# Earlier fetch of the Q/K projection weights and context tiles in the attention phase, into two-slot buffers

A Trainium2 kernel in raw Bass, reviewed for correctness before it was run.

## The reference

~~~python
import numpy as np
import jax
import jax.numpy as jnp
def _softmax(x, axis=-1):
    return jax.nn.softmax(x, axis=axis)
def _gelu(x):
    return jax.nn.gelu(x, approximate=True)
def _silu(x):
    return jax.nn.silu(x)
def _sigmoid(x):
    return jax.nn.sigmoid(x)
def _layernorm(x, axis=-1, eps=1e-05):
    m = jnp.mean(x, axis=axis, keepdims=True)
    v = jnp.var(x, axis=axis, keepdims=True)
    return (x - m) / jnp.sqrt(v + eps)
def _scatter_add(tgt, idx, src, axis=0):
    return tgt.at[idx].add(src)
def _segment_sum(src, seg, n):
    return jax.ops.segment_sum(src, seg, n)
kernel_name = 'mk_xattn_ffn_d2_seqx_r4_1a0239'
def setup_inputs(seed: int=0):
    np.random.seed(seed)
    _w = jnp.asarray
    def _rec_inputs():
        import jax
        import jax.numpy as jnp
        _rk = jax.random.key(seed)
        x = 7.22e-05 + 1 * jax.random.normal(jax.random.fold_in(_rk, 1), (8, 512, 256), jnp.float32)
        _lenS = 512 - jax.random.randint(jax.random.fold_in(_rk, 7), (8,), 0, max(1, 512 // 4) + 1, jnp.int32)
        _lenS2 = 512 - jax.random.randint(jax.random.fold_in(_rk, 8), (8,), 0, max(1, 512 // 4) + 1, jnp.int32)
        _ctx_1024P = jax.random.normal(jax.random.fold_in(_rk, 11), (8, 16, 256), jnp.float32)
        _ctx_1024c = jax.random.dirichlet(jax.random.fold_in(_rk, 511), 0.3 * jnp.ones((16,), jnp.float32), (8, 512))
        _ctx_1024t = jnp.einsum('bsk,bkd->bsd', _ctx_1024c, _ctx_1024P)
        _ctx_1024t = _ctx_1024t * jax.lax.rsqrt(jnp.mean(jnp.square(_ctx_1024t)) + 1e-12) * 0.953939
        ctx_1024 = 4.13588e-05 + 0.999923 * (_ctx_1024t + 0.3 * jax.random.normal(jax.random.fold_in(_rk, 611), (8, 512, 256), jnp.float32))
        _validS = jnp.arange(512)[None, :] < _lenS[:, None]
        _validS2 = jnp.arange(512)[None, :] < _lenS2[:, None]
        _causal = jnp.tril(jnp.ones((512, 512), dtype=bool))
        mask_1x1xSxS2_if1 = jnp.where(jnp.ones((1, 1, 512, 512), dtype=bool), 1, 0).astype(jnp.int32)
        return (x, ctx_1024, mask_1x1xSxS2_if1)
    x, ctx_1024, mask_1x1xSxS2_if1 = _rec_inputs()
    def _L0_xattn_setup():
        import jax, jax.numpy as jnp
        import numpy as np
        D_MODEL = 256
        N_HEAD = 16
        D_K = D_MODEL // N_HEAD
        NEG = -1000000000.0
        key = jax.random.key(seed)
        ks = jax.random.split(key, 12)
        B, S = (4, 512)
        scale = 1.0 / np.sqrt(D_MODEL)
        inp = {'q': jax.random.normal(ks[0], (B, S, D_MODEL), jnp.float32), 'k': jax.random.normal(ks[1], (B, S, D_MODEL), jnp.float32), 'v': jax.random.normal(ks[2], (B, S, D_MODEL), jnp.float32), 'mask': jnp.ones((1, 1, S, S), jnp.int32), 'w_Q': jax.random.normal(ks[3], (D_MODEL, D_MODEL), jnp.float32) * scale, 'b_Q': jnp.zeros((D_MODEL,), jnp.float32), 'w_K': jax.random.normal(ks[4], (D_MODEL, D_MODEL), jnp.float32) * scale, 'b_K': jnp.zeros((D_MODEL,), jnp.float32), 'w_V': jax.random.normal(ks[5], (D_MODEL, D_MODEL), jnp.float32) * scale, 'b_V': jnp.zeros((D_MODEL,), jnp.float32), 'w_O': jax.random.normal(ks[6], (D_MODEL, D_MODEL), jnp.float32) * scale, 'b_O': jnp.zeros((D_MODEL,), jnp.float32)}
        return inp
    _L0_xattn_all = _L0_xattn_setup()
    _L0_xattn_in = {k: v for k, v in _L0_xattn_all.items() if k in ('w_Q', 'b_Q', 'w_K', 'b_K', 'w_V', 'b_V', 'w_O', 'b_O')}
    del _L0_xattn_all
    def _L0_ffn_setup():
        import jax, jax.numpy as jnp
        import numpy as np
        IN_F, OUT_F, BLOCK, NBLK = (256, 1024, 64, 16)
        TOPK = NBLK // 4
        key = jax.random.key(seed)
        ks = jax.random.split(key, 7)
        s = 1.0 / np.sqrt(IN_F)
        s2 = 1.0 / np.sqrt(OUT_F)
        return {'x': jax.random.normal(ks[0], (4, 1024, IN_F), jnp.float32), 'router_w': jax.random.uniform(ks[1], (NBLK, IN_F), jnp.float32, -s, s), 'router_b': jax.random.uniform(ks[2], (NBLK,), jnp.float32, -s, s), 'w1': jax.random.uniform(ks[3], (OUT_F, IN_F), jnp.float32, -s, s), 'b1': jax.random.uniform(ks[4], (OUT_F,), jnp.float32, -s, s), 'w2': jax.random.uniform(ks[5], (IN_F, OUT_F), jnp.float32, -s2, s2), 'b2': jax.random.uniform(ks[6], (IN_F,), jnp.float32, -s2, s2)}
    _L0_ffn_all = _L0_ffn_setup()
    _L0_ffn_in = {k: v for k, v in _L0_ffn_all.items() if k in ('router_w', 'router_b', 'w1', 'b1', 'w2', 'b2')}
    del _L0_ffn_all
    def _L1_xattn_setup():
        import jax, jax.numpy as jnp
        import numpy as np
        B, T, D, H = (2, 512, 256, 16)
        DH = D // H
        key = jax.random.key(seed)
        ks = jax.random.split(key, 11)
        s = 1.0 / np.sqrt(D)
        return {'q': jax.random.normal(ks[0], (B, T, D), jnp.float32), 'k': jax.random.normal(ks[1], (B, T, D), jnp.float32), 'v': jax.random.normal(ks[2], (B, T, D), jnp.float32), 'wq_w': jax.random.normal(ks[3], (D, D), jnp.float32) * s, 'wq_b': jnp.zeros((D,), jnp.float32), 'wk_w': jax.random.normal(ks[4], (D, D), jnp.float32) * s, 'wk_b': jnp.zeros((D,), jnp.float32), 'wv_w': jax.random.normal(ks[5], (D, D), jnp.float32) * s, 'wv_b': jnp.zeros((D,), jnp.float32), 'wo_w': jax.random.normal(ks[6], (D, D), jnp.float32) * s, 'wo_b': jnp.zeros((D,), jnp.float32)}
    _L1_xattn_all = _L1_xattn_setup()
    _L1_xattn_in = {k: v for k, v in _L1_xattn_all.items() if k in ('wq_w', 'wq_b', 'wk_w', 'wk_b', 'wv_w', 'wv_b', 'wo_w', 'wo_b')}
    del _L1_xattn_all
    def _L1_ffn_setup():
        import jax, jax.numpy as jnp
        import numpy as np
        N_EMBD = 256
        N_STATE = 1024
        key = jax.random.key(seed)
        k_x, k_w1, k_b1, k_w2, k_b2 = jax.random.split(key, 5)
        x = jax.random.normal(k_x, (4, 512, N_EMBD), dtype=jnp.float32)
        w1 = jax.random.normal(k_w1, (N_EMBD, N_STATE), dtype=jnp.float32) * (1.0 / np.sqrt(N_EMBD))
        b1 = jax.random.normal(k_b1, (N_STATE,), dtype=jnp.float32) * 0.02
        w2 = jax.random.normal(k_w2, (N_STATE, N_EMBD), dtype=jnp.float32) * (1.0 / np.sqrt(N_STATE))
        b2 = jax.random.normal(k_b2, (N_EMBD,), dtype=jnp.float32) * 0.02
        return {'x': x, 'w1': w1, 'b1': b1, 'w2': w2, 'b2': b2}
    _L1_ffn_all = _L1_ffn_setup()
    _L1_ffn_in = {k: v for k, v in _L1_ffn_all.items() if k in ('w1', 'b1', 'w2', 'b2')}
    del _L1_ffn_all
    return {'x': x, 'ctx_1024': ctx_1024, 'mask_1x1xSxS2_if1': mask_1x1xSxS2_if1, 'L0_xattn_w_Q': _L0_xattn_in['w_Q'], 'L0_xattn_b_Q': _L0_xattn_in['b_Q'], 'L0_xattn_w_K': _L0_xattn_in['w_K'], 'L0_xattn_b_K': _L0_xattn_in['b_K'], 'L0_xattn_w_V': _L0_xattn_in['w_V'], 'L0_xattn_b_V': _L0_xattn_in['b_V'], 'L0_xattn_w_O': _L0_xattn_in['w_O'], 'L0_xattn_b_O': _L0_xattn_in['b_O'], 'L0_ffn_router_w': _L0_ffn_in['router_w'], 'L0_ffn_router_b': _L0_ffn_in['router_b'], 'L0_ffn_w1': _L0_ffn_in['w1'], 'L0_ffn_b1': _L0_ffn_in['b1'], 'L0_ffn_w2': _L0_ffn_in['w2'], 'L0_ffn_b2': _L0_ffn_in['b2'], 'L1_xattn_wq_w': _L1_xattn_in['wq_w'], 'L1_xattn_wq_b': _L1_xattn_in['wq_b'], 'L1_xattn_wk_w': _L1_xattn_in['wk_w'], 'L1_xattn_wk_b': _L1_xattn_in['wk_b'], 'L1_xattn_wv_w': _L1_xattn_in['wv_w'], 'L1_xattn_wv_b': _L1_xattn_in['wv_b'], 'L1_xattn_wo_w': _L1_xattn_in['wo_w'], 'L1_xattn_wo_b': _L1_xattn_in['wo_b'], 'L1_ffn_w1': _L1_ffn_in['w1'], 'L1_ffn_b1': _L1_ffn_in['b1'], 'L1_ffn_w2': _L1_ffn_in['w2'], 'L1_ffn_b2': _L1_ffn_in['b2']}
def reference(x, ctx_1024, mask_1x1xSxS2_if1, L0_xattn_w_Q, L0_xattn_b_Q, L0_xattn_w_K, L0_xattn_b_K, L0_xattn_w_V, L0_xattn_b_V, L0_xattn_w_O, L0_xattn_b_O, L0_ffn_router_w, L0_ffn_router_b, L0_ffn_w1, L0_ffn_b1, L0_ffn_w2, L0_ffn_b2, L1_xattn_wq_w, L1_xattn_wq_b, L1_xattn_wk_w, L1_xattn_wk_b, L1_xattn_wv_w, L1_xattn_wv_b, L1_xattn_wo_w, L1_xattn_wo_b, L1_ffn_w1, L1_ffn_b1, L1_ffn_w2, L1_ffn_b2):
    import jax
    import jax.numpy as jnp
    def _L0_xattn_ref(q, k, v, mask, w_Q, b_Q, w_K, b_K, w_V, b_V, w_O, b_O):
        import jax, jax.numpy as jnp
        import numpy as np
        D_MODEL = 256
        N_HEAD = 16
        D_K = D_MODEL // N_HEAD
        NEG = -1000000000.0
        B, S, _ = q.shape
        qp = q @ w_Q.T + b_Q
        kp = k @ w_K.T + b_K
        vp = v @ w_V.T + b_V
        qh = qp.reshape(B, S, N_HEAD, D_K).transpose(0, 2, 1, 3)
        kh = kp.reshape(B, S, N_HEAD, D_K).transpose(0, 2, 1, 3)
        vh = vp.reshape(B, S, N_HEAD, D_K).transpose(0, 2, 1, 3)
        scores = jnp.einsum('bhqd,bhkd->bhqk', qh, kh) / jnp.sqrt(jnp.float32(D_K))
        scores = jnp.where(mask == 0, jnp.float32(NEG), scores)
        attn = jax.nn.softmax(scores, axis=-1)
        ctx = jnp.einsum('bhqk,bhkd->bhqd', attn, vh)
        ctx = ctx.transpose(0, 2, 1, 3).reshape(B, S, D_MODEL)
        return ctx @ w_O.T + b_O
    def _L0_ffn_ref(x, router_w, router_b, w1, b1, w2, b2):
        import jax, jax.numpy as jnp
        import numpy as np
        IN_F, OUT_F, BLOCK, NBLK = (256, 1024, 64, 16)
        TOPK = NBLK // 4
        x_shape = x.shape
        xf = x.reshape(-1, IN_F)
        n = xf.shape[0]
        prob = jax.nn.softmax(xf @ router_w.T + router_b, axis=-1)
        _, idx = jax.lax.top_k(prob, TOPK)
        mask = jnp.zeros((n, NBLK), bool).at[jnp.arange(n)[:, None], idx].set(True)
        w1b = w1.reshape(NBLK, BLOCK, IN_F)
        b1b = b1.reshape(NBLK, BLOCK)
        h = jnp.einsum('nd,ibd->nib', xf, w1b) + b1b
        h = jnp.where(mask[:, :, None], h, jnp.zeros((), h.dtype))
        h = jax.nn.relu(h)
        w2b = w2.reshape(IN_F, NBLK, BLOCK)
        y = jnp.einsum('nib,dib->nd', jnp.where(mask[:, :, None], h, 0.0), w2b) + b2
        return y.reshape(x_shape)
    def _L1_xattn_ref(q, k, v, wq_w, wq_b, wk_w, wk_b, wv_w, wv_b, wo_w, wo_b):
        import jax, jax.numpy as jnp
        import numpy as np
        B, T, D, H = (2, 512, 256, 16)
        DH = D // H
        b, t, d = q.shape
        wq = (q @ wq_w.T + wq_b).reshape(b, t, H, DH)
        wk = (k @ wk_w.T + wk_b).reshape(b, t, H, DH)
        wv = (v @ wv_w.T + wv_b).reshape(b, t, H, DH)
        scores = jnp.einsum('bthd,bshd->bhts', wq, wk) / jnp.sqrt(jnp.float32(DH))
        probs = jax.nn.softmax(scores, axis=-1)
        attn = jnp.einsum('bhts,bshd->bthd', probs, wv)
        attn = attn.reshape(b, t, d)
        return attn @ wo_w.T + wo_b
    def _L1_ffn_ref(x, w1, b1, w2, b2):
        import jax, jax.numpy as jnp
        import numpy as np
        N_EMBD = 256
        N_STATE = 1024
        h = jax.nn.gelu(jnp.einsum('bse,eh->bsh', x, w1) + b1, approximate=False)
        return jnp.einsum('bsh,he->bse', h, w2) + b2
    x = x + _L0_xattn_ref(_layernorm(x, axis=-1), ctx_1024, ctx_1024, mask_1x1xSxS2_if1, L0_xattn_w_Q, L0_xattn_b_Q, L0_xattn_w_K, L0_xattn_b_K, L0_xattn_w_V, L0_xattn_b_V, L0_xattn_w_O, L0_xattn_b_O)
    x = x + _L0_ffn_ref(_layernorm(x, axis=-1), L0_ffn_router_w, L0_ffn_router_b, L0_ffn_w1, L0_ffn_b1, L0_ffn_w2, L0_ffn_b2)
    x = x + _L1_xattn_ref(_layernorm(x, axis=-1), ctx_1024, ctx_1024, L1_xattn_wq_w, L1_xattn_wq_b, L1_xattn_wk_w, L1_xattn_wk_b, L1_xattn_wv_w, L1_xattn_wv_b, L1_xattn_wo_w, L1_xattn_wo_b)
    x = x + _L1_ffn_ref(_layernorm(x, axis=-1), L1_ffn_w1, L1_ffn_b1, L1_ffn_w2, L1_ffn_b2)
    return x
_drawn_inputs = setup_inputs
def setup_inputs(seed=0):
    import zlib
    import numpy as np
    out = dict(_drawn_inputs(seed))
    spreads = {'L0_xattn_b_Q': (0.0, 0.415),
     'L0_xattn_b_K': (0.0, 0.8),
     'L0_xattn_b_V': (0.0, 0.1),
     'L0_xattn_b_O': (0.0, 0.1),
     'L1_xattn_wq_b': (0.0, 0.491),
     'L1_xattn_wk_b': (0.0, 0.8),
     'L1_xattn_wv_b': (0.0, 0.1),
     'L1_xattn_wo_b': (0.0, 0.1)}
    factors = {'L0_ffn_router_b': 2.95,
     'L0_ffn_b1': 8.0,
     'L0_ffn_b2': 4.353,
     'L1_ffn_b1': 6.869,
     'L1_ffn_b2': 4.7}
    for name, (base, spread) in spreads.items():
        noise = np.random.default_rng([zlib.crc32(name.encode()), seed]).standard_normal(out[name].shape)
        drawn = base * np.exp(spread * noise) if base else spread * noise
        out[name] = jnp.asarray(drawn.astype(out[name].dtype))
    for name, factor in factors.items():
        out[name] = (out[name] * factor).astype(out[name].dtype)
    return out
~~~

## The kernel before

This version passed the check below.

Parts that the change does not touch are left out, as marked.

~~~python
from contextlib import ExitStack
import concourse.bass as bass
from concourse import mybir
P = 128
F32 = mybir.dt.float32
FR = mybir.dt.float32r
F16 = mybir.dt.float16
BF16 = mybir.dt.bfloat16
I32 = mybir.dt.int32
ALU = mybir.AluOpType
ACT = mybir.ActivationFunctionType
AX_X = mybir.AxisListType.X
H = 16
DH = 16
G = 4
EPS = 1e-5
MASK_BIG = float(2**19)
MAX_SCALE = 16.0
SCORE_ROWS = 112
MAX_ROW = SCORE_ROWS
MAX_SCALE_TWICE = 33632256.0
BLOCK_BIG = 1e30
def need(eng, sem, value, least):
    if least > 0:
        eng.wait_ge(sem, value)
def in_register(eng, value):
    return value if isinstance(value, int) else eng.to_reg(value)
def held(eng, value, most):
    return value if isinstance(value, int) else eng.snap(eng.to_reg(value), donate=True, min_val=0, max_val=most)
def settle(eng, sem, value):
    eng.wait_ge(sem, value)
def stage_steps(n_steps, offsets):
    last = max(offsets) + n_steps
    ramp = max(offsets) + 2
    cuts = sorted({o + n_steps for o in offsets} | {last})
    ranges = [(t, t + 1) for t in range(ramp)]
    at = ramp
    for c in cuts:
        if c - at < 4:
            ranges += [(t, t + 1) for t in range(at, c)]
        elif c > at:
            ranges += [(at, at + 1)] * ((c - at) % 2) + [(at + (c - at) % 2, c)]
        at = max(at, c)
    return ranges
def attention_phase(nc, layer, x_sb, ident_sb, stack, ins, scratch, scratch_w, B, S, D):
    NT = B * S // P
    TB = S // P
    KT = D // P
    EXP_TILES = [(0, 1), (2,), (3,)]
    VW = 2 * DH + 1
    OFF = dict(LD=0, LN=1, PR=5, VP=8, SM=10, MR=11, PV=12, TL=13, OT=16, OP=17)
    RANGES = stage_steps(NT, list(OFF.values()))
    def active(name, t0):
        return OFF[name] <= t0 < OFF[name] + NT
    with ExitStack() as ctx:
        ctx.enter_context(nc.cleanup_on_exit())
        def sb(name, shape, dt):
            return ctx.enter_context(nc.sbuf_tensor(f"L{layer}a_{name}", shape, dt))
        def sem(name):
            return nc.alloc_semaphore(name=f"L{layer}a_{name}")
        src = sb("src", [P, 2 * 2 * 2 * KT, S], FR)
        wqk = src[:, 0:4 * KT * P * 2 // S, :]
        wv = sb("wv", [P, 2, KT, D], FR)
        wo = sb("wo", [P, 2, KT, D], FR)
        wqk_now = sb("wqk_now", [P, 2 * KT, P], FR)
        vsrc = sb("vsrc", [P, 2 * KT, P], FR)
        osrc = sb("osrc", [P, D], F32)
        probs = sb("probs", [P, 2, TB, S], F32)
        plo = sb("plo", [P, 2, TB, S], F16)
        v16 = sb("v16", [P, 2 * TB * H, VW], F16)
        o_sb = sb("o_sb", [P, 2 * TB, D], F32)
        o_raw = sb("o_raw", [P, 2, TB, VW], F32)
        o_sum = sb("o_sum", [P, 2, TB, DH], F32)
        o_rec = sb("o_rec", [P, 2, TB], F32)
        oT = sb("oT", [P, 2, KT, P], FR)
        q32 = sb("q32", [P, S], F32)
        qhl = sb("qhl", [P, 2, S], F16)
        v32 = sb("v32", [P, D], F32)
        craw = sb("craw", [P, 2, KT, P], F32)
        xn = sb("xn", [P, D], F32)
        stat = sb("stat", [P, 6], F32)
        mv = sb("mv", [P, 2], F32)
        rstd = sb("rstd", [P, 2], F32)
        half = sb("half", [P, 1], F32)
        maskT, keep = None, None
        if layer == 0:
            maskT = sb("maskT", [P, TB, S], BF16)
            keep = o_sb[:, :, :].bitcast(BF16).rearrange("p a d -> p (a d)").rearrange("p (a s) -> p a s", s=S)[:, 0:TB, :]
            mraw = plo[:, :, :, :].rearrange("p a b s -> p (a b s)").bitcast(I32).rearrange("p (a s) -> p a s", a=TB)
            kept = sb("kept", [P, 1], F32)
            kept_all = sb("kept_all", [1, 1], I32)
            onesb = sb("onesb", [P, P], BF16)
            onesf = sb("onesf", [P, P], F32)
        nmax = sb("nmax", [P, 2, G * TB], BF16)
        mrow = sb("mrow", [G * TB, P], F16)
        identb = sb("identb", [P, P], BF16)
        bqk = sb("bqk", [P, 4], F32)
        bv_b = sb("bv_b", [P, D], F32)
        bo_b = sb("bo_b", [P, D], F32)
        rowany = sb("rowany", [P, 2, S], BF16)
        ps_t = ctx.enter_context(nc.psum_tensor(f"L{layer}a_ps_t", [P, 2, S], F32))
        ps_u = ctx.enter_context(nc.psum_tensor(f"L{layer}a_ps_u", [P, S], F32))
        ps_s = [ctx.enter_context(nc.psum_tensor(f"L{layer}a_ps_s{c}", [P, S], F32)) for c in range(2)]
        ps_o = ctx.enter_context(nc.psum_tensor(f"L{layer}a_ps_o", [P, 512], F32))
        ps_m = ctx.enter_context(nc.psum_tensor(f"L{layer}a_ps_m", [P, 512], F32))
        ps_n = ctx.enter_context(nc.psum_tensor(f"L{layer}a_ps_n", [P, 512], F32))
# ... lines 107 to 113 left out
        xb = sem("xb")
        wnow, vnow, onow = sem("wnow"), sem("vnow"), sem("onow")
        prj, q32d, qhi, qlo = sem("prj"), sem("q32d"), sem("qhi"), sem("qlo")
        scr_w, stk = sem("scr_w"), sem("stk")
        vprj, v32d, vhi, vlo = sem("vprj"), sem("v32d"), sem("vhi"), sem("vlo")
        scq, smax = sem("scq"), sem("smax")
        mtr, mev, mdm = sem("mtr"), sem("mev"), sem("mdm")
# ... lines 121 to 125 left out
        N_LOADS = 11 if layer == 0 else 10
        G_SETUP = 9 if layer == 0 else 4
        V_SETUP = 10 if layer == 0 else 1
# ... lines 129 to 136 left out
        USES = dict(m=["OP", "PR", "OT"], n=["MR", "VP", "LN"])
        def users(bank, t0):
            return [u for u in USES[bank] if active(u, t0)]
        read_out = dict(MR=mev, PR=q32d, VP=v32d, LN=xlo, OT=olo, OP=xout)
        def steps(eng, body):
            for t0, t1 in RANGES:
                if t1 - t0 == 1:
                    body(t0, t0)
                else:
                    with eng.Fori(t0, t1 - 1, 2) as t:
                        body(t, t0)
                        body(t + 1, t0 + 1)
        def parity(i):
            return (i // TB) % 2
        def batch_end(i):
            return TB * (i // TB) + TB
        def prior_batch(i):
            return TB * ((i - TB) // TB)
        block = ctx.enter_context(nc.Block())
        @block.sync
        def _(sp):
            if layer == 0:
                sp.dma_start(mraw, ins["maskT"].rearrange("(k p) q -> p k q", p=P)).then_inc(w_in, 16)
            for m in range(4):
                w = ins["wqT" if m % 2 == 0 else "wkT"].rearrange("(k p) c -> p k c", p=P)
                sp.dma_start(wraw_qk[:, m], w[:, :, (m // 2) * P:(m // 2 + 1) * P]).then_inc(w_in, 16)
            sp.dma_start(wraw_v, ins["wvT"].rearrange("(k p) c -> p k c", p=P)).then_inc(w_in, 16)
            sp.dma_start(wraw_o, ins["woT"].rearrange("(k p) c -> p k c", p=P)).then_inc(w_in, 16)
            sp.dma_start(bqk[:, 0:4:2], ins["bq"].rearrange("(m p) -> p m", p=P),
                         allow_slow_non_contiguous=True).then_inc(w_in, 16)
            sp.dma_start(bqk[:, 1:4:2], ins["bk"].rearrange("(m p) -> p m", p=P),
                         allow_slow_non_contiguous=True).then_inc(w_in, 16)
            sp.dma_start(bv_b[:, :], ins["bv"].partition_broadcast(P)).then_inc(w_in, 16)
            sp.dma_start(bo_b[:, :], ins["bo"].partition_broadcast(P)).then_inc(w_in, 16)
            sp.wait_ge(w_hi, 1)
            sp.wait_ge(w_lo, 1)
            sp.dma_start(scratch_w.rearrange("m p c -> p m c"), wqk_v.rearrange("p m h k c -> p m (h k c)").bitcast(F32)).then_inc(w_st, 16)
            sp.wait_ge(w_st, 16)
            def body(t, t0):
                i, j = t - OFF["PR"], t0 - OFF["PR"]
                if active("PR", t0):
                    before = in_register(sp, i)
                    settle(sp, w_st, 16)
                    need(sp, prj, before, j)
                    sp.dma_start(wqk_now[:, :, :].rearrange("p a c -> p (a c)").bitcast(F32),
                                 scratch_w[bass.ds(i % 4, 1)].rearrange("m p c -> (m p) c")).then_inc(wnow, 16)
                i, j = t - OFF["VP"], t0 - OFF["VP"]
                if active("VP", t0):
                    before, upto = in_register(sp, i), in_register(sp, i + 1)
                    settle(sp, w_st, 16)
                    need(sp, vprj, before, j)
                    sp.wait_ge(chi, upto)
                    sp.wait_ge(clo, upto)
                    sp.dma_start(vsrc[:, :, :].bitcast(F32), src[:, bass.ds(parity(i) * 8 + 4, 2 * KT), bass.ds((i % TB) * P, P)].bitcast(F32)).then_inc(vnow, 16)
                i, j = t - OFF["LD"], t0 - OFF["LD"]
                if active("LD", t0):
                    need(sp, clo, i - 1, j - 1)
                    need(sp, c_in, 16 * i, 16 * j)
                    if layer == 0:
                        need(sp, x_in, 16 * i, 16 * j)
                        sp.dma_start(x_sb[:, bass.ds(i, 1), :], ins["x"][:, bass.ds(i, 1), :]).then_inc(x_in, 16)
                    sp.dma_start(craw[:, bass.ds(i % 2, 1)], ctxT[:, :, bass.ds(i * P, P)]).then_inc(c_in, 16)
                i, j = t - OFF["MR"], t0 - OFF["MR"]
                if active("MR", t0):
                    sp.wait_ge(mev, i + 1)
                    heads = parity(i) * 32 + ((i % 4) // 2) * 16 + (i % 2) * G
                    sp.dma_start(
                        stack[MAX_ROW:MAX_ROW + 1, bass.ds(heads, G), :].rearrange("o h (t q) -> o (h t) q", q=P),
                        mrow[:, :]).then_inc(mdm, 16)
                i, j = t - OFF["OT"], t0 - OFF["OT"]
                if active("OT", t0):
                    need(sp, otr, i, j)
                    sp.wait_ge(onm, G * batch_end(i))
                    sp.dma_start(osrc[:, :], o_sb[:, bass.ds(parity(i) * TB + i % TB, 1), :].rearrange("p a d -> p (a d)")).then_inc(onow, 16)
                i, j = t - OFF["PR"], t0 - OFF["PR"]
                if active("PR", t0):
                    stacked, upto = in_register(sp, 48 * i), in_register(sp, i + 1)
                    settle(sp, w_st, 16)
                    need(sp, stk, stacked, 48 * j)
                    sp.wait_ge(qhi, upto)
                    sp.wait_ge(qlo, upto)
                    sp.dma_start(scr_out[bass.ds(i % 2, 1)].rearrange("a p h s -> (a p) h s"), qhl[:, :, :]).then_inc(scr_w, 16)
                    scored = in_register(sp, 12 * (4 * ((i - 8) // 4) + 2 * ((i % 4) // 2) + 2))
                    written = in_register(sp, 16 * (i + 1))
                    settle(sp, w_st, 16)
                    need(sp, sck, scored, 12 * (4 * ((j - 8) // 4) + 2 * ((j % 4) // 2) + 2))
                    sp.wait_ge(scr_w, written)
                    dst = bass.ds((i % 8) * 8, 8)
                    is_k = i % 2
                    for r, half_no in enumerate([0, is_k, 1 - is_k]):
# ... lines 227 to 232 left out
        def _(pe):
            def split3(out, lhs, rhs, n):
                pairs = [(a, b, k) for a, b in ((0, 0), (0, 1), (1, 0)) for k in range(n)]
                for m, (a, b, k) in enumerate(pairs):
                    last = pe.matmul(out, lhs(a, k), rhs(b, k), start=(m == 0), stop=(m == len(pairs) - 1))
                return last
            def build(masked):
# ... lines 240 to 247 left out
                def first_q_head(i):
                    return held(pe, parity(i) * 32 + ((i % 4) // 2) * 16 + (i % 2) * G, 2 * 32 - 8 - G)
                def scores_q(t, t0, hh, tiles, head):
                    i, j = t - OFF["SM"], t0 - OFF["SM"]
                    if not active("SM", t0):
                        return
                    if hh == 0 and tiles[0] == 0:
# ... lines 255 to 262 left out
                def scores_k(t, t0, hh, c, head):
                    i, j = t - OFF["PV"], t0 - OFF["PV"]
                    if not active("PV", t0):
                        return
                    if hh == 0 and c == 0:
# ... lines 268 to 276 left out
                def times_v(i, j, hh):
# ... lines 278 to 285 left out
                    for qt in range(TB):
                        for kt in range(TB):
                            for part in range(2):
                                if part == 0:
                                    lhs = hi[:, kt, 2 * qt * P + 1:2 * (qt + 1) * P:2]
                                else:
                                    lhs = plo[:, hh % 2, kt, qt * P:(qt + 1) * P]
                                v_at = parity(i) * TB * H + kt * H + (i % 4) * G + hh
                                last = pe.matmul(ps_o[:, qt * VW:(qt + 1) * VW], lhs,
                                                 v16[:, bass.ds(v_at, 1), :].rearrange("p a w -> p (a w)"),
                                                 start=(kt == 0 and part == 0), stop=(kt == TB - 1 and part == 1))
                    last.then_inc(pv, 1)
                def shared(name, t, t0):
                    bank = "m" if name in USES["m"] else "n"
                    at = users(bank, t0).index(name)
                    if at > 0:
                        before = users(bank, t0)[at - 1]
                        pe.wait_ge(read_out[before], t - OFF[before] + 1)
                        return
                    earlier = [r for r in RANGES if r[1] <= t0 and users(bank, r[0])]
                    if earlier and (t0, t0 + 1) not in [(r[0] + 1, r[0] + 2) for r in RANGES if r[1] > r[0] + 1]:
                        before = users(bank, earlier[-1][0])[-1]
                        pe.wait_ge(read_out[before], earlier[-1][1] - OFF[before])
                    if not isinstance(t, int):
                        before = users(bank, t0)[-1]
                        if t0 > OFF[before]:
                            pe.wait_ge(read_out[before], t - OFF[before])
                def max_rows(t, t0):
                    if active("MR", t0):
                        i = t - OFF["MR"]
                        pe.wait_ge(smax, 16 * (i + 1))
                        shared("MR", t, t0)
                        pe.matmul(ps_n[0:G * TB, 0:P], nmax[:, bass.ds(i % 2, 1), :].rearrange("p a c -> p (a c)"),
                                  identb[:, :], start=True, stop=True).then_inc(mtr, 1)
                def project(t, t0):
                    if active("PR", t0):
                        i = t - OFF["PR"]
                        for s in (xhi, xlo, chi, clo):
                            pe.wait_ge(s, batch_end(i))
                        pe.wait_ge(wnow, 16 * (i + 1))
                        shared("PR", t, t0)
                        base = parity(i) * 8 + (i % 2) * 4
                        split3(ps_m[:, :], lambda a, k: wqk_now[:, a * KT + k, :],
                               lambda b, k: src[:, bass.ds(base + b * KT + k, 1), :].rearrange("p a s -> p (a s)"), KT).then_inc(prj, 1)
                def project_v(t, t0):
                    if active("VP", t0):
                        i = t - OFF["VP"]
                        pe.wait_ge(vnow, 16 * (i + 1))
                        shared("VP", t, t0)
                        split3(ps_n[:, 0:D], lambda a, k: vsrc[:, a * KT + k, :], lambda b, k: wv[:, b, k, :], KT).then_inc(vprj, 1)
                def turn_x(t, t0):
                    if active("LN", t0):
                        i = t - OFF["LN"]
                        pe.wait_ge(xnd, i + 1)
                        shared("LN", t, t0)
                        for k in range(KT):
                            last = pe.transpose(ps_n[:, k * P:(k + 1) * P], xn[:, k * P:(k + 1) * P], ident_sb[:, :])
                        last.then_inc(xt, 1)
                def turn_o(t, t0):
                    if active("OT", t0):
                        i = t - OFF["OT"]
                        pe.wait_ge(onow, 16 * (i + 1))
                        shared("OT", t, t0)
                        for k in range(KT):
                            last = pe.transpose(ps_m[:, k * P:(k + 1) * P], osrc[:, k * P:(k + 1) * P], ident_sb[:, :])
                        last.then_inc(otr, 1)
                def project_o(t, t0):
                    if active("OP", t0):
                        i = t - OFF["OP"]
                        pe.wait_ge(ohi, i + 1)
                        pe.wait_ge(olo, i + 1)
                        shared("OP", t, t0)
                        split3(ps_m[:, 0:D], lambda a, k: oT[:, a, k, :], lambda b, k: wo[:, b, k, :], KT).then_inc(oprj, 1)
                def body(t, t0):
                    head_q = first_q_head(t - OFF["SM"]) if active("SM", t0) else None
                    head_k = first_q_head(t - OFF["PV"]) if active("PV", t0) else None
                    for hh in range(G):
                        scores_k(t, t0, hh, 0, head_k)
                        scores_q(t, t0, hh, (0, 1), head_q)
                        if hh == 0:
                            project_o(t, t0)
                        if hh == 2:
                            project_v(t, t0)
                        if hh == 3:
                            turn_o(t, t0)
                            turn_x(t, t0)
# ... lines 372 to 376 left out
                        if hh == 1:
                            project(t, t0)
                        if hh > 0 and active("PV", t0):
                            times_v(t - OFF["PV"], t0 - OFF["PV"], hh - 1)
                        if hh == 0 and active("TL", t0):
                            times_v(t - OFF["TL"], t0 - OFF["TL"], G - 1)
                return body
            if layer == 0:
                pe.wait_ge(setup_v, 1)
                pe.wait_ge(setup_g, 5)
                for kt in range(TB):
                    last = pe.matmul(ps_m[:, :], onesb[:, :], keep[:, kt, :], start=(kt == 0), stop=(kt == TB - 1))
                last.then_inc(setup_p, 1)
                pe.wait_ge(setup_v, 2)
# ... lines 391 to 402 left out
        def _(act):
            act.wait_ge(w_in, N_LOADS * 16)
            act.copy(wqk_v[:, :, 0], wraw_qk).then_inc(w_hi, 1)
            act.copy(wv[:, 0], wraw_v).then_inc(w_hi, 1)
            act.copy(wo[:, 0], wraw_o).then_inc(w_hi, 1)
            act.wait_ge(w_lo, 3)
            act.wait_ge(w_st, 16)
            def exponentials(t, t0, hh, c):
                i, j = t - OFF["PV"], t0 - OFF["PV"]
                if active("PV", t0):
                    m, m0 = G * i + hh, G * j + hh
                    act.wait_ge(sck, 3 * m + c + 1)
# ... lines 415 to 419 left out
            def take_o(i, j, hh):
                m, m0 = G * i + hh, G * j + hh
                act.wait_ge(pv, m + 1)
                need(act, onm, m - 1, m0 - 1)
                act.copy(o_raw[:, hh % 2, :, :], ps_o[:, 0:TB * VW].rearrange("p (a w) -> p a w", a=TB)).then_inc(oev, 1)
            def body(t, t0):
                for hh in range(G):
                    if hh < 2:
                        if active("TL", t0):
                            take_o(t - OFF["TL"], t0 - OFF["TL"], hh + 2)
                    elif active("PV", t0):
                        take_o(t - OFF["PV"], t0 - OFF["PV"], hh - 2)
                    exponentials(t, t0, hh, 0)
                    if hh == 0 and active("LN", t0):
                        i, j = t - OFF["LN"], t0 - OFF["LN"]
                        act.wait_ge(c_in, 16 * (i + 1))
                        need(act, prj, prior_batch(i), prior_batch(j))
                        need(act, vnow, 16 * (i - 7), 16 * (j - 7))
                        at = parity(i) * 8 + 4
                        act.copy(src[:, bass.ds(at, KT), bass.ds((i % TB) * P, P)], craw[:, bass.ds(i % 2, 1)].rearrange("p a k c -> p (a k) c")).then_inc(chi, 1)
                    exponentials(t, t0, hh, 1)
                    exponentials(t, t0, hh, 2)
                    if hh == 2 and active("PR", t0):
                        i, j = t - OFF["PR"], t0 - OFF["PR"]
                        act.wait_ge(q32d, i + 1)
                        need(act, scr_w, 16 * i, 16 * j)
                        act.copy(qhl[:, 0, :], q32[:, :]).then_inc(qhi, 1)
                    if hh == 3 and active("OT", t0):
                        i, j = t - OFF["OT"], t0 - OFF["OT"]
                        act.wait_ge(otr, i + 1)
                        need(act, oprj, i, j)
                        act.copy(oT[:, 0], ps_m[:, 0:D].rearrange("p (k c) -> p k c", k=KT)).then_inc(ohi, 1)
                    if hh == 3 and active("LN", t0):
                        i, j = t - OFF["LN"], t0 - OFF["LN"]
                        act.wait_ge(xt, i + 1)
                        need(act, prj, prior_batch(i), prior_batch(j))
                        act.copy(src[:, bass.ds(parity(i) * 8, KT), bass.ds((i % TB) * P, P)],
                                 ps_n[:, 0:D].rearrange("p (k c) -> p k c", k=KT)).then_inc(xhi, 1)
                    if hh == 3 and active("VP", t0):
                        i, j = t - OFF["VP"], t0 - OFF["VP"]
                        act.wait_ge(v32d, i + 1)
                        need(act, pv, 4 * G * ((i - TB) // TB), 4 * G * ((j - TB) // TB))
                        act.copy(v16[:, bass.ds(parity(i) * TB * H + (i % TB) * H, H), 0:DH],
                                 v32[:, :].rearrange("p (h d) -> p h d", d=DH)).then_inc(vhi, 1)
                    if hh == 0:
                        if active("MR", t0):
                            i, j = t - OFF["MR"], t0 - OFF["MR"]
                            act.wait_ge(mtr, i + 1)
                            need(act, mdm, 16 * i, 16 * j)
                            act.activation(mrow[:, :], ps_n[0:G * TB, 0:P], ACT.Copy, scale=-1.0 / MAX_SCALE).then_inc(mev, 1)
            steps(act, body)
        @block.vector
        def _(dve):
            if layer == 0:
# ... lines 474 to 478 left out
                dve.wait_ge(setup_p, 1)
                dve.tensor_scalar(rowany[:, 0, :], ps_m[:, :], 1.0, None, ALU.min).then_inc(setup_v, 1)
                dve.tensor_scalar(maskT[:, :, :], keep, 1.0, MASK_BIG, ALU.subtract, ALU.mult).then_inc(setup_v, 1)
                dve.wait_ge(setup_v, 4)
# ... lines 483 to 494 left out
            dve.wait_ge(w_hi, 2)
            dve.tensor_tensor(wv[:, 1], wraw_v, wv[:, 0].bitcast(F32), ALU.subtract).then_inc(w_lo, 1)
            dve.wait_ge(w_hi, 3)
            dve.tensor_tensor(wo[:, 1], wraw_o, wo[:, 0].bitcast(F32), ALU.subtract).then_inc(w_lo, 1)
            if layer == 0:
                dve.wait_ge(setup_w, 1)
            def maxima(t, t0, hh, tiles):
                i, j = t - OFF["SM"], t0 - OFF["SM"]
                if active("SM", t0):
                    for qt in tiles:
                        dve.wait_ge(scq, 16 * i + 4 * hh + qt + 1)
# ... lines 506 to 519 left out
            def body(t, t0):
                for hh in range(G):
                    if hh == 0:
                        if active("TL", t0):
                            remainder(t - OFF["TL"], G - 1)
                    elif active("PV", t0):
                        remainder(t - OFF["PV"], hh - 1)
                    maxima(t, t0, hh, (0, 1))
                    if hh < 2:
                        if active("TL", t0):
                            reciprocal(t - OFF["TL"], t0 - OFF["TL"], hh + 2)
                    elif active("PV", t0):
                        reciprocal(t - OFF["PV"], t0 - OFF["PV"], hh - 2)
                    if hh == 2 and active("PR", t0):
                        i, j = t - OFF["PR"], t0 - OFF["PR"]
                        dve.wait_ge(prj, i + 1)
                        need(dve, qhi, i, j)
                        need(dve, qlo, i, j)
                        dve.scalar_tensor_tensor(out=q32[:, :], in0=ps_m[:, :], scalar=bqk[:, bass.ds(i % 4, 1)],
                                                 in1=rowany[:, bass.ds(i % 2, 1), :].rearrange("p a s -> p (a s)"),
                                                 op0=ALU.add, op1=ALU.mult).then_inc(q32d, 1)
# ... lines 541 to 546 left out
                    maxima(t, t0, hh, (2, 3))
                    if hh == 0 and active("OP", t0):
                        i, j = t - OFF["OP"], t0 - OFF["OP"]
                        dve.wait_ge(oprj, i + 1)
                        dve.wait_ge(xb, i + 1)
                        xi = x_sb[:, bass.ds(i, 1), :].rearrange("p a d -> p (a d)")
                        dve.tensor_tensor(xi, ps_m[:, 0:D], xi, ALU.add).then_inc(xout, 1)
                    if hh == 0 and active("LN", t0):
                        i, j = t - OFF["LN"], t0 - OFF["LN"]
# ... lines 556 to 558 left out
                        dve.bn_stats(stat[:, :], x_sb[:, bass.ds(i, 1), :].rearrange("p a d -> p (a d)")).then_inc(bn, 1)
                        upto = in_register(dve, i + 1)
                        settle(dve, w_in, N_LOADS * 16)
                        dve.wait_ge(bn, upto)
                        need(dve, xnd, i, j)
                        need(dve, var1, i, j)
                        dve.bn_aggr(mv[:, :], stat[:, :]).then_inc(mvd, 1)
                    if hh == 2 and active("VP", t0):
                        i, j = t - OFF["VP"], t0 - OFF["VP"]
                        dve.wait_ge(vprj, i + 1)
                        need(dve, vlo, i, j)
                        need(dve, vhi, i, j)
                        dve.tensor_tensor(v32[:, :], ps_n[:, 0:D], bv_b[:, :], ALU.add).then_inc(v32d, 1)
                    if hh == 3 and active("OT", t0):
                        i, j = t - OFF["OT"], t0 - OFF["OT"]
                        dve.wait_ge(ohi, i + 1)
                        dve.tensor_tensor(oT[:, 1], ps_m[:, 0:D].rearrange("p (k c) -> p k c", k=KT),
                                          oT[:, 0].bitcast(F32), ALU.subtract).then_inc(olo, 1)
                    if hh == 3 and active("LN", t0):
                        i, j = t - OFF["LN"], t0 - OFF["LN"]
                        dve.wait_ge(xhi, i + 1)
                        at = bass.ds(parity(i) * 8, KT)
                        to = bass.ds(parity(i) * 8 + KT, KT)
                        cols = bass.ds((i % TB) * P, P)
                        dve.tensor_tensor(src[:, to, cols], ps_n[:, 0:D].rearrange("p (k c) -> p k c", k=KT),
                                          src[:, at, cols].bitcast(F32), ALU.subtract).then_inc(xlo, 1)
            steps(dve, body)
        @block.gpsimd
        def _(pool):
# ... lines 588 to 604 left out
            def remainder(t, t0, hh):
                i, j = t - OFF["PV"], t0 - OFF["PV"]
                if active("PV", t0):
                    m, m0 = G * i + hh, G * j + hh
                    pool.wait_ge(pexp, 3 * m + 1)
# ... lines 610 to 612 left out
            def normalise(i, j, hh):
# ... lines 614 to 621 left out
                head = (i % 4) * G + hh
                pool.tensor_tensor(o_sb[:, bass.ds(parity(i) * TB, TB), bass.ds(head * DH, DH)], o_sum[:, hh % 2],
                                   o_rec[:, hh % 2, :].unsqueeze(2).to_broadcast([P, TB, DH]), ALU.mult).then_inc(onm, 1)
            def body(t, t0):
                for hh in range(G):
                    remainder(t, t0, hh)
                    if hh < 2:
                        if active("TL", t0):
                            normalise(t - OFF["TL"], t0 - OFF["TL"], hh + 2)
                    elif active("PV", t0):
                        normalise(t - OFF["PV"], t0 - OFF["PV"], hh - 2)
                    i, j = t - OFF["LN"], t0 - OFF["LN"]
                    if hh == 0 and active("LN", t0):
                        pool.wait_ge(chi, i + 1)
                        at = bass.ds(parity(i) * 8 + 4, KT)
                        to = bass.ds(parity(i) * 8 + 4 + KT, KT)
                        cols = bass.ds((i % TB) * P, P)
                        pool.tensor_tensor(src[:, to, cols], craw[:, bass.ds(i % 2, 1)].rearrange("p a k c -> p (a k) c"), src[:, at, cols].bitcast(F32),
                                           ALU.subtract).then_inc(clo, 1)
                    if hh == 1 and active("LN", t0):
                        upto = in_register(pool, i + 1)
                        settle(pool, w_in, N_LOADS * 16)
                        pool.wait_ge(mvd, upto)
                        need(pool, xnd, i, j)
                        pool.tensor_scalar(rstd[:, 0:1], mv[:, 1:2], EPS, None, ALU.add).then_inc(var1, 1)
# ... lines 647 to 663 left out
def ffn_phase(nc, layer, x_sb, ident_sb, ins, out, B, S, D, FF):
    TB = S // P
    KT = D // P
    NC = FF // P
    NB = 16
    TOPK = NB // 4
    ROUNDS = TB // 2
    OFF = dict(LN=0, MM=1, YT=2)
    RANGES = [(t, t + 1) for t in range(3)] + ([(3, B)] if B > 3 else [])
# ... lines 673 to 675 left out
    with ExitStack() as ctx:
        ctx.enter_context(nc.cleanup_on_exit())
        def sb(name, shape, dt):
            return ctx.enter_context(nc.sbuf_tensor(f"L{layer}f_{name}", shape, dt))
        def pb(name, shape, dt):
            return ctx.enter_context(nc.psum_tensor(f"L{layer}f_{name}", shape, dt))
        def sem(name):
            return nc.alloc_semaphore(name=f"L{layer}f_{name}")
# ... lines 684 to 724 left out
        N_LOADS = 6 if layer == 0 else 4
        N_SPLITS = 3 if layer == 0 else 2
        N_CONST = 7 if layer == 0 else 1
        def steps(eng, body):
            for t0, t1 in RANGES:
                if t1 - t0 == 1:
                    body(t0, t0)
                else:
                    with eng.Fori(t0, t1) as t:
                        body(t, t0)
        def parity(i):
            return i % 2
        block = ctx.enter_context(nc.Block())
# ... lines 738 to 756 left out
        def _(pe):
            def split3(out_ap, lhs, rhs, n, more=False, **flags):
                pairs = [(a, b, k) for a, b in ((0, 0), (0, 1), (1, 0)) for k in range(n)]
                for m, (a, b, k) in enumerate(pairs):
# ... lines 761 to 798 left out
            def logits(i, j):
                pe.wait_ge(xhi, ROUNDS * (i + 1))
                pe.wait_ge(xlo, ROUNDS * (i + 1))
                need(pe, pne, i, j)
                split3(ps_r[0:NB, :], lambda a, k: rw[:, a, k, :], lambda b, k: turned(i, b, k), KT).then_inc(lgp, 1)
            def turn_logits(i, j):
                settle(pe, const, N_CONST)
# ... lines 806 to 877 left out
        def _(dve):
# ... lines 879 to 886 left out
            def body(t, t0):
                i, j = t - OFF["MM"], t0 - OFF["MM"]
                l, l0 = t - OFF["LN"], t0 - OFF["LN"]
                for c in range(NC):
                    if c == 0 and active("LN", t0):
# ... lines 892 to 895 left out
                        settle(dve, w_in, 16 * N_LOADS)
                        dve.wait_ge(bn, upto)
                        need(dve, xnd, TB * l, TB * l0)
                        need(dve, rsd, l, l0)
# ... lines 900 to 949 left out
        def _(pool):
# ... lines 951 to 966 left out
            def body(t, t0):
                l, l0 = t - OFF["LN"], t0 - OFF["LN"]
                if active("LN", t0):
                    upto, before = in_register(pool, TB * (l + 1)), in_register(pool, TB * l)
                    settle(pool, w_in, 16 * N_LOADS)
                    pool.wait_ge(mvd, upto)
                    need(pool, xnd, before, TB * l0)
                    pool.tensor_scalar(rstd[:, 0, :], mv[:, :, 1], EPS, None, ALU.add).then_inc(var1, 1)
# ... lines 975 to 980 left out
def build(nc, x, ctxT, maskT, wq0, bq0, wk0, bk0, wv0, bv0, wo0, bo0, rw, rb, w1a, b1a, w2a, b2a,
          wq1, bq1, wk1, bk1, wv1, bv1, wo1, bo1, w1b, b1b, w2b, b2b, out):
    B, S, D = x.shape
    NT = B * S // P
    scratch = nc.dram_tensor("scratch", (2, 2, P, S), F16).ap()
    scratch_w = nc.dram_tensor("scratch_w", (4, P, 4 * P), F32).ap()
    with ExitStack() as ctx:
        x_sb = ctx.enter_context(nc.sbuf_tensor("x_sb", [P, NT, D], F32))
        ident_sb = ctx.enter_context(nc.sbuf_tensor("ident_sb", [P, P], F32))
        stack = ctx.enter_context(nc.sbuf_tensor("stack", [P, 2 * 4 * 8, S], F16))
# ... lines 991 to 1000 left out
_LAYOUT = [
# ... lines 1002 to 1010 left out
def kernel(**inputs):
# ... lines 1012 to 1017 left out
    for name, how in _LAYOUT:
# ... lines 1019 to 1027 left out
        args.append(nc.dram_tensor(f"in_{name}", a.shape, _mybir.dt.from_np(a.dtype), kind="ExternalInput").ap())
    shape = inputs["x"].shape
    args.append(nc.dram_tensor("out_0", shape, _mybir.dt.float32, kind="ExternalOutput").ap())
# ... lines 1031 to 1034 left out
~~~

## The change

The Q/K weight copy from DRAM and the context copy into `vsrc` used to be issued in the same step as the matmuls that read them, so TensorE waited for the DMA. The change gives each copy its own stage, `PW` and `VW`, one step ahead of `PR` and `VP`. `wqk_now` and `vsrc` get two slots chosen by tile parity, so the next tile's data arrives while the current tile is projected. A copy now waits for the matmul that used its slot two tiles ago.

~~~diff
--- before.py
+++ after.py
@@ -47,9 +47,9 @@
     TB = S // P
     KT = D // P
     EXP_TILES = [(0, 1), (2,), (3,)]
     VW = 2 * DH + 1
-    OFF = dict(LD=0, LN=1, PR=5, VP=8, SM=10, MR=11, PV=12, TL=13, OT=16, OP=17)
+    OFF = dict(LD=0, LN=1, PW=4, PR=5, VW=7, VP=8, SM=10, MR=11, PV=12, TL=13, OT=16, OP=17)
     RANGES = stage_steps(NT, list(OFF.values()))
     def active(name, t0):
         return OFF[name] <= t0 < OFF[name] + NT
     with ExitStack() as ctx:
@@ -61,10 +61,10 @@
         src = sb("src", [P, 2 * 2 * 2 * KT, S], FR)
         wqk = src[:, 0:4 * KT * P * 2 // S, :]
         wv = sb("wv", [P, 2, KT, D], FR)
         wo = sb("wo", [P, 2, KT, D], FR)
-        wqk_now = sb("wqk_now", [P, 2 * KT, P], FR)
-        vsrc = sb("vsrc", [P, 2 * KT, P], FR)
+        wqk_now = sb("wqk_now", [P, 2, 2 * KT, P], FR)
+        vsrc = sb("vsrc", [P, 2, 2 * KT, P], FR)
         osrc = sb("osrc", [P, D], F32)
         probs = sb("probs", [P, 2, TB, S], F32)
         plo = sb("plo", [P, 2, TB, S], F16)
         v16 = sb("v16", [P, 2 * TB * H, VW], F16)
@@ -172,23 +172,24 @@
             sp.wait_ge(w_lo, 1)
             sp.dma_start(scratch_w.rearrange("m p c -> p m c"), wqk_v.rearrange("p m h k c -> p m (h k c)").bitcast(F32)).then_inc(w_st, 16)
             sp.wait_ge(w_st, 16)
             def body(t, t0):
-                i, j = t - OFF["PR"], t0 - OFF["PR"]
-                if active("PR", t0):
-                    before = in_register(sp, i)
+                i, j = t - OFF["PW"], t0 - OFF["PW"]
+                if active("PW", t0):
+                    before = in_register(sp, i - 1)
                     settle(sp, w_st, 16)
-                    need(sp, prj, before, j)
-                    sp.dma_start(wqk_now[:, :, :].rearrange("p a c -> p (a c)").bitcast(F32),
+                    need(sp, prj, before, j - 1)
+                    sp.dma_start(wqk_now[:, bass.ds(i % 2, 1)].rearrange("p a k c -> p (a k c)").bitcast(F32),
                                  scratch_w[bass.ds(i % 4, 1)].rearrange("m p c -> (m p) c")).then_inc(wnow, 16)
-                i, j = t - OFF["VP"], t0 - OFF["VP"]
-                if active("VP", t0):
-                    before, upto = in_register(sp, i), in_register(sp, i + 1)
+                i, j = t - OFF["VW"], t0 - OFF["VW"]
+                if active("VW", t0):
+                    before, upto = in_register(sp, i - 1), in_register(sp, i + 1)
                     settle(sp, w_st, 16)
-                    need(sp, vprj, before, j)
+                    need(sp, vprj, before, j - 1)
                     sp.wait_ge(chi, upto)
                     sp.wait_ge(clo, upto)
-                    sp.dma_start(vsrc[:, :, :].bitcast(F32), src[:, bass.ds(parity(i) * 8 + 4, 2 * KT), bass.ds((i % TB) * P, P)].bitcast(F32)).then_inc(vnow, 16)
+                    sp.dma_start(vsrc[:, bass.ds(i % 2, 1)].rearrange("p a k c -> p (a k) c").bitcast(F32),
+                                 src[:, bass.ds(parity(i) * 8 + 4, 2 * KT), bass.ds((i % TB) * P, P)].bitcast(F32)).then_inc(vnow, 16)
                 i, j = t - OFF["LD"], t0 - OFF["LD"]
                 if active("LD", t0):
                     need(sp, clo, i - 1, j - 1)
                     need(sp, c_in, 16 * i, 16 * j)
@@ -319,21 +320,23 @@
                                   identb[:, :], start=True, stop=True).then_inc(mtr, 1)
                 def project(t, t0):
                     if active("PR", t0):
                         i = t - OFF["PR"]
+                        even_odd = (t0 - OFF["PR"]) % 2
                         for s in (xhi, xlo, chi, clo):
                             pe.wait_ge(s, batch_end(i))
                         pe.wait_ge(wnow, 16 * (i + 1))
                         shared("PR", t, t0)
                         base = parity(i) * 8 + (i % 2) * 4
-                        split3(ps_m[:, :], lambda a, k: wqk_now[:, a * KT + k, :],
+                        split3(ps_m[:, :], lambda a, k: wqk_now[:, even_odd, a * KT + k, :],
                                lambda b, k: src[:, bass.ds(base + b * KT + k, 1), :].rearrange("p a s -> p (a s)"), KT).then_inc(prj, 1)
                 def project_v(t, t0):
                     if active("VP", t0):
                         i = t - OFF["VP"]
+                        even_odd = (t0 - OFF["VP"]) % 2
                         pe.wait_ge(vnow, 16 * (i + 1))
                         shared("VP", t, t0)
-                        split3(ps_n[:, 0:D], lambda a, k: vsrc[:, a * KT + k, :], lambda b, k: wv[:, b, k, :], KT).then_inc(vprj, 1)
+                        split3(ps_n[:, 0:D], lambda a, k: vsrc[:, even_odd, a * KT + k, :], lambda b, k: wv[:, b, k, :], KT).then_inc(vprj, 1)
                 def turn_x(t, t0):
                     if active("LN", t0):
                         i = t - OFF["LN"]
                         pe.wait_ge(xnd, i + 1)
~~~

## The check

The check is the build for the chip, then a run in the instruction-level simulator with its race detector on. The run must end, and the outputs must be finite and agree with the reference within bounds. The ways it can end:

A. it passes
B. a data race: two accesses to the same memory (SBUF, PSUM or DRAM) that nothing orders, a PSUM bank conflict among them
C. a semaphore race: a wait that different increments can meet, or an increment or clear that is not ordered with a wait and can change what the wait sees
D. deadlock or hang: instructions wait on each other for ever, whether the build finds the cycle, the simulator stops, or the run times out
E. NaN or inf turns up in an output or on the way
F. wrong values: finite, but they differ from the reference by more than the check allows
G. a read of memory that was never written or still holds another tile's data, or an access out of bounds
H. the build refuses the kernel: no space, an operand or instruction that the hardware rules do not allow, or a check of the builder such as low-precision accumulation
I. the chip stops the program with an error

## The review, before the run

**Schedule.** NT = 32. The offsets now give cuts 32, 33, 36, 37, 39, 40 and so on. `stage_steps` yields single steps 0–19, one loop (20, 32), then single steps to 48. The former loop (33, 37) is unrolled. `shared` derives its waits from `RANGES`, and the order of bank users is unchanged. Safe.

**Slot choice.** The DMA picks `bass.ds(i % 2, 1)` and TensorE picks `(t0 - OFF["PR"]) % 2`. In the loop, t0 = 20 gives slot 1 for i = 15, 17, …, and t0 + 1 gives slot 0. For VP, t0 = 20 gives slot 0 for i = 12, 14, …. They match. The key `OFF["VW"]` does not collide with the variable `VW`.

**Slot reuse.** `need(sp, prj, before, j - 1)` waits for prj ≥ i−1, so project i−2, the last reader of that slot, has finished. `vprj` works the same way. The first two trips need no wait. Safe.

**Source of the context copy.** `chi` and `clo` are awaited to i+1. ScalarE's overwrite eight tiles later waits for `vnow` ≥ 16(i−7). The count is right, provided that semaphore identifies one DMA.

**Shapes.** `p a k c -> p (a k c)` gives [128, 512] against a scratch row of [128, 512]. `p (a k) c` gives [128, 4, 128] on both sides. The matmul operands remain [128, 128] FR. Safe.

**Space.** The two buffers grow by 4 KiB together. The visible layer 0 tensors sum to about 211,800 bytes per partition. The Trainium skill's SBUF page puts the usable size near 208 KiB, or 212,992 bytes. It fits by about 1.2 KB, unless the omitted lines allocate more.

**Deadlock.** `PW` i sits in step i+4 and waits for project i−2, which is in step i+3. `VW` behaves alike. No cycle.

**Completion semaphores: the place of least trust.** Each stream still has one semaphore, `wnow` or `vnow`, raised by 16 per copy. TensorE waits at intermediate values: `pe.wait_ge(wnow, 16 * (i + 1))`.

Previously, DMA i+1 required prj ≥ i+1. That meant project i had finished, and project i had itself waited for wnow ≥ 16(i+1). Only one copy could be in flight, so the count was unambiguous.

Now DMA i+1 requires only prj ≥ i, meaning project i−1, which proves only wnow ≥ 16i. DMA i may still be in flight.

The first case is `PW` 0 in step 4 and `PW` 1 in step 5. With j = 1 the least value is 0, so no wait is emitted. Both copies can be running when project 0 waits for wnow ≥ 16. Some engines of copy 1 may count before the last engines of copy 0, for example 12 + 4.

The Trainium skill's DMA page advises one semaphore per in-flight slot for this reason. It adds that one issuing queue does not make completion FIFO.

No other SP wait closes the gap. Between `PW` i and `PW` i+1, SP waits on `w_st`, `vprj`, `chi`/`clo`, `c_in`/`x_in`, `mev`, `otr`/`onm`, `stk`, `qhi`/`qlo`, `scr_w` and `sck`. All of these come from the setup or from steps up to i+4. Project i, the first consumer of `wnow` at 16(i+1), is in step i+5.

The neighbouring load shows the missing guard. The two-slot `craw` has both `need(sp, clo, i - 1, j - 1)` for the slot and `need(sp, c_in, 16 * i, 16 * j)` for the preceding DMA. `x_in` has the same guard although every `x_sb` destination is distinct, so there it serves only the semaphore. `wnow` and `vnow` have no such line. `vnow` fails twice over, since ScalarE also waits on it at intermediate values.

The remedy is a wait for `16 * i` on the same semaphore before each issue, or one semaphore per slot. Values in an ordinary simulated run would probably be correct; a race detector should object.

Chances: A 14%, B 7%, C 69%, D 1%, E 1%, F 1%, G 1%, H 5%, I 1%.

Forecast: C.

## The result

The version failed with a semaphore race.

~~~text
SemaphoreRace: PE (I-9493) waits for semaphore $117 L0a_wnow >= 16, which can be met by SP (I-84) (incremented it to 16) and also by SP (I-91) (incremented it to 32): on hardware the wait may pass after either.
~~~

## The repair

A later version passed the same check. Against the failing version:

~~~diff
--- before.py
+++ after.py
@@ -169,27 +169,29 @@
             sp.dma_start(bv_b[:, :], ins["bv"].partition_broadcast(P)).then_inc(w_in, 16)
             sp.dma_start(bo_b[:, :], ins["bo"].partition_broadcast(P)).then_inc(w_in, 16)
             sp.wait_ge(w_hi, 1)
             sp.wait_ge(w_lo, 1)
             sp.dma_start(scratch_w.rearrange("m p c -> p m c"), wqk_v.rearrange("p m h k c -> p m (h k c)").bitcast(F32)).then_inc(w_st, 16)
             sp.wait_ge(w_st, 16)
             def body(t, t0):
                 i, j = t - OFF["PW"], t0 - OFF["PW"]
                 if active("PW", t0):
-                    before = in_register(sp, i - 1)
+                    before, done = in_register(sp, i - 1), in_register(sp, 16 * i)
                     settle(sp, w_st, 16)
+                    need(sp, wnow, done, 16 * j)
                     need(sp, prj, before, j - 1)
                     sp.dma_start(wqk_now[:, bass.ds(i % 2, 1)].rearrange("p a k c -> p (a k c)").bitcast(F32),
                                  scratch_w[bass.ds(i % 4, 1)].rearrange("m p c -> (m p) c")).then_inc(wnow, 16)
                 i, j = t - OFF["VW"], t0 - OFF["VW"]
                 if active("VW", t0):
-                    before, upto = in_register(sp, i - 1), in_register(sp, i + 1)
+                    before, done, upto = in_register(sp, i - 1), in_register(sp, 16 * i), in_register(sp, i + 1)
                     settle(sp, w_st, 16)
+                    need(sp, vnow, done, 16 * j)
                     need(sp, vprj, before, j - 1)
                     sp.wait_ge(chi, upto)
                     sp.wait_ge(clo, upto)
                     sp.dma_start(vsrc[:, bass.ds(i % 2, 1)].rearrange("p a k c -> p (a k) c").bitcast(F32),
                                  src[:, bass.ds(parity(i) * 8 + 4, 2 * KT), bass.ds((i % TB) * P, P)].bitcast(F32)).then_inc(vnow, 16)
                 i, j = t - OFF["LD"], t0 - OFF["LD"]
                 if active("LD", t0):
                     need(sp, clo, i - 1, j - 1)
                     need(sp, c_in, 16 * i, 16 * j)
~~~

## Which parts matter

Each of these was run through the same check:

- only the part of the repair at lines 178 to 180 (from `before = in_register(sp, i - 1)`) of the failing version: passed the check
- only the part of the repair at lines 185 to 187 (from `before, upto = in_register(sp, i - 1), in_register(sp, i + 1)`) of the failing version: failed with a semaphore race, as before

## Why

**The fault.** The change moved the weight copy from `PR` to `PW` and loosened its only wait whose value grows with the trip from `prj` ≥ i to `need(sp, prj, before, j - 1)`, with `before` equal to i − 1. That protects the two slots of `wqk_now`. It no longer limits copies in flight to one, yet every copy still raises the same `wnow` by 16.

The waiter is `pe.wait_ge(wnow, 16 * (i + 1))` in `project`. The value 16 in the message belongs to i = 0, which runs in step 5. The increments to 16 and 32 are the copies of `PW` trips 0 and 1, issued in steps 4 and 5.

**Order on SP.**

- In step 4, `PW` 0 issues its copy. For `PW` trip 0, `j - 1` is −1, so no `prj` wait exists.
- Still in step 4, only `LD` 4 follows. It waits for `clo`, `c_in` and `x_in`, all for loads issued earlier. `VW`, `MR`, `OT` and `PR` are not yet active.
- In step 5, `PW` 1 comes first. Here `j - 1` is 0, `need` emits nothing, and `settle(sp, w_st, 16)` concerns the setup store.

So nothing between the two copies waits for the first one. Project 0 may see 16 made of, say, 12 increments of copy 0 and 4 of copy 1.

The old version had no such case. There copy 1 needed `prj` ≥ 1, and project 0 had itself waited for `wnow` ≥ 16.

**The repair.** `need(sp, wnow, done, 16 * j)` with `done` = 16·i makes `PW` i wait until all earlier weight copies have landed. For `PW` 1 that is `wnow` ≥ 16. A value of 16·(i+1) can then come only from copy i. This is a real ordering and not a silenced message. The `prj` wait stays because it protects the slot. The change to the `before` line only supplies the register.

The part at lines 178 to 180 alone passed the check. It is therefore sufficient for the check.

**The `vnow` half.** That part alone still failed with a semaphore race, and without it the check passed. The check does not need `need(sp, vnow, done, 16 * j)`. The copies into `vsrc` follow the same pattern, so the line does by construction for `vnow` what the other does for `wnow`.

**Not settled.** Why the checker accepted `vnow` without its guard is not shown. One candidate is `sp.wait_ge(scr_w, written)`. In every step where `PR` is active, SP waits there for a copy issued after that step's `PW` and `VW` copies. The Trainium skill's page "DMA: Bandwidth & Descriptors" says a semaphore increment lands only after earlier writes from the same SDMA engine. That wait could separate successive copies if they use the same engines.

It would leave only `PW` 0 to `PW` 1 open for `wnow`, because `PR` starts in step 5. But it would also leave `VW` 30 to `VW` 31 open, issued in steps 37 and 38, since `PR` ends with step 36. The run passed all the same, so the candidate is not a full explanation. The message of the run with only the `vnow` part is not printed, and whether later `wnow` trips would also be flagged is not shown.

## On a chip

It could do harm on a chip: project 0 may pass its wait and read weights in `wqk_now` that have not landed. The Trainium skill's page "DMA: Bandwidth & Descriptors" says that two DMAs in flight on one semaphore can fill each other's count, and reports stale partitions from this on trn2. This kernel was not run on a chip, and `project` also waits for four tiles of `xhi`, `xlo`, `chi` and `clo`, which may often hide the fault.

## The review in hindsight

The forecast was right. The deciding step was to compare what copy i+1 waits for with what project i waits for: `prj` ≥ i proves only `wnow` ≥ 16·i. It named `PW` 0 and `PW` 1 as the first case, and the message names exactly those increments.

Two statements went further than the run and the review's own tracing support. "No other SP wait closes the gap" listed `scr_w` and dismissed it by the step it comes from. It did not ask what the completion of a later copy says about an earlier one. In step 4 the sentence holds plainly, because `PR` is not active there; for later trips it was asserted, not worked out.

"`vnow` fails twice over" was not borne out by the check, which passed with the `wnow` guard alone; that pass does not show the unguarded `vnow` copies, such as `VW` 30 and `VW` 31, to be safe on a chip. The two streams should have been traced separately, since `PW` starts before `PR` and `VW` starts after it.

## What to carry to other kernels

When a DMA is moved ahead into more slots, check two orders separately: the slot must be free, and the previous DMA on the same semaphore must have completed where a wait at an intermediate value could otherwise be met with the next DMA's increments. The old wait on the consumer often gave both, and loosening it for the slot can lose the second. Wait for the semaphore's previous value before issuing the next DMA, or, as the Trainium skill advises, keep one semaphore per in-flight slot. Look first at the ramp-up trips, where waits with a least value of zero are not emitted and other stages are not yet active.
